# A change to a kernel

A Trainium2 kernel in raw Bass. Each change is traced through the code before it is run; then its result is given, and at the end why.

## The inputs

From the reference program:

~~~python
kernel_name = 'mk_gnn_ffn_d1_gnn_r8_54e299'
~~~

The reference program's inputs, by name, type and shape:

~~~text
x: float32 [1250, 1024]
src: int32 [40000]
dst: int32 [40000]
L0_gnn_rms_w: float32 [1024]
L0_gnn_W_down: float32 [1024, 256]
L0_gnn_Wl: float32 [256, 256]
L0_gnn_Wr: float32 [256, 256]
L0_gnn_att: float32 [4, 64]
L0_gnn_W_up: float32 [256, 1024]
L0_ffn_Wq: float32 [512, 1024]
L0_ffn_keys: float32 [4, 128, 2, 64]
L0_ffn_down_embed: float32 [2048, 1024]
L0_ffn_up_embed: float32 [2048, 1024]
L0_ffn_Wg: float32 [512, 1024]
L0_ffn_Wu: float32 [512, 1024]
L0_ffn_Wd: float32 [1024, 512]
~~~

## The kernel

This version passes the check below. Parts that the changes do not touch are left out, as marked.

~~~python
from contextlib import ExitStack
import concourse.bass as bass
from concourse import mybir
F32 = mybir.dt.float32
BF16 = mybir.dt.bfloat16
I32 = mybir.dt.int32
U32 = mybir.dt.uint32
ALU = mybir.AluOpType
ACT = mybir.ActivationFunctionType
AX = mybir.AxisListType
P = 128
BIG = 3.0e38
def gnn_then_peer_ffn(nc, x, src, dst, rms_w, w_down, w_l, w_r, att, w_up, wq_t, keys_t, down_t, up, wg_t, wu_t,
                      wd_t, out):
    N, D = x.shape
    HID = w_down.shape[1]
    HEADS, HD = att.shape
    NT = -(-N // P)
    LAST = N - (NT - 1) * P
    KD = D // P
    KH = HID // P
    T = 8
    HT = T // 2
    CH = T * P
    NCH = src.shape[0] // CH
    MAXV = NT * NCH + 2
    ROW = HID + HEADS
    SLOT = HD + 1
    NG = NT // 2
    GT = 2 * P
    QH = wq_t.shape[1] // (2 * HEADS)
    NK = keys_t.shape[3]
    TOP = 8
    INTER = wg_t.shape[1]
    KI = INTER // P
    NE = up.shape[0]
    NX = NE // NK
    QE = 4
    EB = NE // P // QE
    KEYP = 2 * HEADS
    assert KD * P == D and NG * 2 == NT and HEADS * HD == HID and NK == P and QH * 2 == P
    with ExitStack() as ctx:
        def sb(name, shape, dt=F32):
            return ctx.enter_context(nc.sbuf_tensor(name, shape, dt))
        def sem(name):
            return ctx.enter_context(nc.semaphore(name))
        xs = sb("xs", [P, NT, D])
        acc_all = sb("acc_all", [P, NT + 1, HEADS, SLOT])
        wup_s = sb("wup_s", [P, KH, D])
        ident = sb("ident", [P, P])
        ident_b = sb("ident_b", [P, P], BF16)
        iota_row = sb("iota_row", [P, P])
        iota_part = sb("iota_part", [P, 1])
        win_base = sb("win_base", [P, NT + 1])
        win_node = sb("win_node", [P, NT + 1])
        stats = sb("stats", [P, NT, 2, 6])
        meanvar = sb("meanvar", [P, NT, 2])
        nrm = sb("nrm", [P, 4, NT])
        pace_act = sb("pace_act", [P, 1])
        pace_dve = sb("pace_dve", [P, 1])
        pace_pool = sb("pace_pool", [P, 2], I32)
        zero_pool = sb("zero_pool", [P, 1], I32)
        WS = KD * INTER
        slot = [sb("slot0", [P, WS]), sb("slot1", [P, WS])]
        keys_s = sb("keys_s", [P, HEADS, 2, NK])
        wq_s = slot[0][:].rearrange("p (k n) -> p k n", k=KD)
        wg_s = slot[1][:].rearrange("p (k n) -> p k n", k=KD)
        AR = 27 * 1024
        arena = sb("arena", [P, AR])
        at = [0]
        def carve(n, dt=F32):
            w = n if dt != BF16 else n // 2
            v = arena[:, at[0]:at[0] + w]
            at[0] += w
            assert at[0] <= AR, at[0]
            return v if dt == F32 else v.bitcast(dt)
        xr3 = carve((NT + 1) * 3 * HID, BF16).rearrange("p (t s n) -> p t s n", t=NT + 1, s=3)
        att_b = carve(KH * HEADS).rearrange("p (k h) -> p k h", k=KH)
        dcol = carve(NCH * T)
        m_all = carve((NT + 1) * HEADS).rearrange("p (t h) -> p t h", t=NT + 1)
        visits = carve(2 * MAXV, I32).rearrange("p (a v) -> p a v", a=2)
        n_pairs = carve(2, I32)
        g_at = at[0]
        xla = carve(NT * ROW).rearrange("p (t n) -> p t n", t=NT)
        xl, al = xla[:, :, 0:HID], xla[:, :, HID:ROW]
        xr = carve(NT * HID).rearrange("p (t n) -> p t n", t=NT)
        s_at = at[0]
        wdn_s = carve(KD * HID).rearrange("p (k n) -> p k n", k=KD)
        wlr_s = carve(KH * 2 * HID).rearrange("p (k n) -> p k n", k=KH)
        zt = carve(KH * GT).rearrange("p (k c) -> p k c", k=KH)
        assert at[0] - s_at >= NT * HID
        s_res = arena[:, s_at:s_at + NT * HID].rearrange("p (t n) -> p t n", t=NT)
        rms_s = carve(KD)
        att_s = carve(HID)
        att2_s = carve(HID)
        dst_i = carve(NCH * T, I32)
        m_self = carve(NT * HEADS, BF16)
        e_self = carve(NT * HEADS)
# ... lines 99 to 102 left out
        visits_n = carve(MAXV)
        chunk_up = carve(NCH * T)
        chunk_dn = carve(NCH * T)
        assert WS >= 4 * D
        xn = slot[1][:, 0:2 * D].rearrange("p (i d) -> p i d", i=2)
        xnt = slot[1][:, 2 * D:4 * D].rearrange("p (k c) -> p k c", k=KD)
        visits_f = slot[1][:, 0:3 * MAXV].rearrange("p (a v) -> p a v", a=3)
        tmp320 = slot[1][:, 3 * MAXV:3 * MAXV + 2 * NCH * T].rearrange("p (a n) -> p a n", a=2)
        at[0] = g_at
        gath = carve(T * ROW).rearrange("p (t n) -> p t n", t=T)
        msg = [carve(T * HID).rearrange("p (t n) -> p t n", t=T) for _ in range(2)]
        wgt = carve(T * HEADS * SLOT).rearrange("p (t n) -> p t n", t=T)
        relu_t = carve(T * HID).rearrange("p (b n) -> p b n", b=2)
        oh_e = carve(T * P).rearrange("p (t n) -> p t n", t=T)
        oh_d = [carve(CH, BF16) for _ in range(2)]
        mask = carve(CH, BF16)
        drow = carve(CH, I32)
        idx = carve(T, I32)
        score_r = carve(2 * HEADS * HT * P, BF16).rearrange("p (b n) -> p b n", b=2)
        fold = carve(HEADS * HT * P, BF16).rearrange("p (h n) -> p h n", h=HEADS)
        dcol_c = [carve(T) for _ in range(2)]
        al_c = carve(T * HEADS)
        e_e = [carve(T * HEADS) for _ in range(2)]
        e_b = carve(T * HEADS, BF16)
        z_e = carve(T * HEADS)
        cmax = carve(HEADS)
        m_w = carve(HEADS, BF16)
# ... lines 130 to 138 left out
        f_at = at[0]
        o_s = carve(2 * HID).rearrange("p (i n) -> p i n", i=2)
        o_t = carve(KH * GT).rearrange("p (k c) -> p k c", k=KH)
        rden = carve(2 * HEADS).rearrange("p (i h) -> p i h", i=2)
# ... lines 143 to 148 left out
        COMP = 2 * HEADS * NK + 2 * HEADS * NX + 1
# ... lines 150 to 171 left out
        def parts(c):
            a, b = HEADS * NK, HEADS * NX
            return (c[:, 0:a].rearrange("p (h n) -> p h n", h=HEADS),
                    c[:, a:2 * a].rearrange("p (h n) -> p h n", h=HEADS),
                    c[:, 2 * a:2 * a + b].rearrange("p (h n) -> p h n", h=HEADS),
                    c[:, 2 * a + b:2 * a + 2 * b].rearrange("p (h n) -> p h n", h=HEADS),
                    c[:, COMP - 1:COMP])
        ps = ctx.enter_context(nc.psum_tensor("ps", [P, 8, 512], F32))
        def banks(a, n=1):
            return ps[:, a:a + n, :].rearrange("p b n -> p (b n)")
        xl_dram = nc.dram_tensor("xl_rows", (NT * P, ROW), F32, kind="Internal").ap()
        comp_dram = nc.dram_tensor("comp_rows", (NT, P, COMP), F32, kind="Internal").ap()
# ... lines 184 to 199 left out
        attb_zero = sem("attb_zero")
        attb_in = sem("attb_in")
        xl_out = sem("xl_out")
        bnd_ready = sem("bnd_ready")
        bnd_ps = sem("bnd_ps")
        sz_ready = sem("sz_ready")
        sp_ready = sem("sp_ready")
        tab_ready = sem("tab_ready")
        drow_in = sem("drow_in")
        idx_in = sem("idx_in")
        drow_free = sem("drow_free")
        idx_free = sem("idx_free")
        idx_seen = sem("idx_seen")
        g_in = [sem("g_in_a"), sem("g_in_b")]
        g_free = [sem("g_free_a"), sem("g_free_b")]
        ohd_ready = sem("ohd_ready")
        mask_ready = sem("mask_ready")
        mw_ready = sem("mw_ready")
        xre_ps = [sem("xre_ps_a"), sem("xre_ps_b")]
        msg_ready = [sem("msg_ready_a"), sem("msg_ready_b")]
        turn_ps = [sem("turn_ps_a"), sem("turn_ps_b")]
        relu_ready = [sem("relu_ready_a"), sem("relu_ready_b")]
        e_ps = sem("e_ps")
# ... lines 223 to 225 left out
        bc_copied = sem("bc_copied")
        fold_done = sem("fold_done")
        m_ready = sem("m_ready")
        me_ps = sem("me_ps")
# ... lines 230 to 273 left out
        yx_added = sem("yx_added")
        out_done = sem("out_done")
        block = ctx.enter_context(nc.Block())
        def phase(eng, n):
            eng.drain()
            eng.sem_inc(phase_done, 1)
            eng.wait_ge(phase_done, 5 * n)
        def run_visits(eng, front, both, last):
            later = eng.value_load(n_pairs[0:1, 1:2], min_val=NT // 2 - 1, max_val=MAXV // 2 - 2)
            front(0, 0)
            with eng.Fori(0, later) as i:
                both(1, 2 * i + 1, 2 * i)
                both(0, 2 * i + 2, 2 * i + 1)
            both(1, 2 * later + 1, 2 * later)
            last(2 * later + 1)
        def window_of(eng, v):
            return eng.value_load(visits[0:1, 0, bass.ds(v, 1)], min_val=0, max_val=NT)
        def chunk_of(eng, v):
            return eng.value_load(visits[0:1, 1, bass.ds(v, 1)], min_val=0, max_val=NCH - 1)
        @block.sync
        def _(sp):
            sp.dma_start(xs[:, 0:NT - 1, :], x[0:(NT - 1) * P, :].rearrange("(t p) d -> p t d", p=P)).then_inc(x_in, 16)
            sp.wait_ge(x_pad0, 1)
            sp.dma_start(xs[0:LAST, NT - 1, :], x[(NT - 1) * P:N, :]).then_inc(x_tail, 16)
            sp.dma_start(wdn_s, w_down.rearrange("(k p) n -> p k n", p=P)).then_inc(gw_in, 16)
            sp.dma_start(rms_s, rms_w).then_inc(gw_in, 16)
            sp.dma_start(wlr_s[:, :, 0:HID], w_l.rearrange("(k p) n -> p k n", p=P)).then_inc(gw_in, 16)
            sp.dma_start(wlr_s[:, :, HID:2 * HID], w_r.rearrange("(k p) n -> p k n", p=P)).then_inc(gw_in, 16)
            sp.dma_start(att_s, att.rearrange("(o h) d -> o (h d)", o=1).broadcast_to((P, HID))).then_inc(ew_in, 16)
            sp.dma_start(dst_i.rearrange("p (c t) -> p c t", t=T), dst.rearrange("(c p t) -> p c t", p=P, t=T)).then_inc(ew_in, 16)
            sp.wait_ge(attb_zero, 1)
# ... lines 305 to 310 left out
            sp.wait_ge(keys_zero, 1)
            for r in range(2):
                for a in range(2):
                    sp.dma_start(keys_s[QH * r:QH * r + QH, 2 * a:2 * a + 2, r, :],
                                 keys_t[:, a, r::2, :]).then_inc(fw_in, 16)
            sp.wait_ge(al_ready, 1)
            sp.dma_start(xl_dram.rearrange("(t p) n -> p t n", p=P), xla).then_inc(xl_out, 16)
            phase(sp, 1)
            sp.dma_start(wg_s, wg_t.rearrange("(k p) n -> p k n", p=P)).then_inc(fw_in, 16)
            def sp_front(par, v, before=None):
                c = chunk_of(sp, v)
                sp.wait_ge(idx_seen, v + 1)
                sp.wait_ge(idx_free, v + 1)
                sp.dma_start(idx, src[bass.ds(c * CH, CH)].rearrange("(p t) -> p t", t=T)).then_inc(idx_in, 16)
                sp.wait_ge(drow_free, v + 1)
                sp.dma_start(drow, dst[bass.ds(c * CH, CH)].rearrange("(o n) -> o n", o=1).broadcast_to((P, CH)))\
                    .then_inc(drow_in, 16)
            run_visits(sp, sp_front, sp_front, lambda v: None)
            phase(sp, 2)
            sp.dma_start(wu_s, wu_t.rearrange("(k p) n -> p k n", p=P)).then_inc(fw2_in, 16)
            sp.dma_start(wd_s, wd_t.rearrange("(k p) n -> p k n", p=P)).then_inc(fw2_in, 16)
            sp.wait_ge(fw2_in, 32)
            phase(sp, 3)
            with sp.Fori(0, NT) as t:
                sp.wait_ge(comp_ready, t + 1)
                sp.dma_start(comp_dram[bass.ds(t, 1), :, :].rearrange("o p n -> p (o n)"), comp).then_inc(comp_out, 16)
            sp.wait_ge(comp_out, 16 * NT + 16)
            phase(sp, 4)
            for q in range(QE):
                with sp.Fori(0, NG) as g:
                    for i in range(2):
                        sp.wait_ge(cmp_free, 2 * NG * q + 2 * g + i + 1)
                        sp.dma_start(cmp_in[:, i, :], comp_dram[bass.ds(2 * g + i, 1), :, :].rearrange("o p n -> p (o n)"))\
                            .then_inc(cmp_in_s[i], 16)
            sp.wait_ge(yx_added, NG * QE)
# ... lines 346 to 349 left out
        def _(pool):
            pool.memset(xs[:, NT - 1, :], 0.0).then_inc(x_pad0, 1)
            pool.memset(keys_s[:], 0.0).then_inc(keys_zero, 1)
            pool.memset(zero_pool[:], 0)
            pool.memset(att_b, 0.0).then_inc(attb_zero, 1)
            pool.memset(ident[:], 0.0).then_inc(const_ready, 1)
            pool.memset(ident_b[:], 0.0).then_inc(const_ready, 1)
            pool.wait_ge(const_ready, 2)
            for m in (ident, ident_b):
                pool.affine_select(out=m[:], in_=m[:], compare_op=ALU.not_equal, fill=1.0, base=0,
                                   pattern=[[-1, P]], channel_multiplier=1).then_inc(const_ready, 1)
            kw = dict(allow_small_or_imprecise_dtypes=True)
            pool.iota(iota_row[:], [[1, P]], base=0, channel_multiplier=0, **kw).then_inc(const_ready, 1)
            pool.iota(iota_part[:], [[0, 1]], base=0, channel_multiplier=1, **kw).then_inc(const_ready, 1)
            pool.iota(win_base[:], [[P, NT + 1]], base=0, channel_multiplier=0, **kw).then_inc(const_ready, 1)
            pool.iota(chunk_up.rearrange("p (c t) -> p c t", t=T), [[1, NCH], [0, T]], base=1, channel_multiplier=0, **kw)\
                .then_inc(const_ready, 1)
            pool.iota(chunk_dn.rearrange("p (c t) -> p c t", t=T), [[-1, NCH], [0, T]], base=NCH, channel_multiplier=0, **kw)\
                .then_inc(const_ready, 1)
            pool.iota(win_node[:], [[P, NT + 1]], base=0, channel_multiplier=1, **kw).then_inc(const_ready, 1)
            pool.iota(visits_n, [[1, MAXV]], base=0, channel_multiplier=0, **kw).then_inc(const_ready, 1)
            pool.wait_ge(const_ready, 11)
            pool.wait_ge(xl_out, 16)
            pool.sem_inc(idx_seen, 1)
            phase(pool, 1)
            def pool_front(par, v, before=None):
                for b in range(2):
                    if b == 0:
                        pool.wait_ge(idx_in, 16 * v + 16)
                    pool.wait_ge(g_free[b], v + 1)
                    pace = pool.tensor_tensor(pace_pool[:, b:b + 1], zero_pool[:], zero_pool[:], ALU.add)
                    if b == 1:
                        pace.then_inc(idx_seen, 1)
                    for t in range(b * HT, b * HT + HT):
                        pool.indirect_dma_start(gath[:, t, :], None, xl_dram[:, :],
                                                bass.IndirectOffsetOnAxis(ap=idx[:, t:t + 1], axis=0)).then_inc(g_in[b], 16)
            run_visits(pool, pool_front, pool_front, lambda v: None)
            for n in (2, 3, 4):
                phase(pool, n)
            def experts(q):
                b = q % 2
                pool.dma_start(slot[2 * b][:, :].rearrange("p (k n) -> p k n", k=KD),
                             down_t[:, q * EB * P:(q + 1) * EB * P].rearrange("(k p) n -> p k n", p=P)).then_inc(dw_in[b], 16)
                pool.dma_start(slot[2 * b + 1][:, :].rearrange("p (k n) -> p k n", k=EB),
                             up[q * EB * P:(q + 1) * EB * P, :].rearrange("(k p) n -> p k n", p=P)).then_inc(dw_in[b], 16)
            for q in range(QE):
                if q >= 2:
                    pool.wait_ge(yx_ps, NG * (q - 1))
                experts(q)
        @block.scalar
        def _(act):
            act.sem_inc(xnt_ready, 1)
            act.wait_ge(var_ready, 1)
            act.activation(nrm[:, 1, :], nrm[:, 0, :], ACT.Sqrt).then_inc(sd_ready, 1)
            act.wait_ge(var_ready, 2)
            act.activation(nrm[:, 3, :], nrm[:, 2, :], ACT.Sqrt).then_inc(sd_ready, 1)
            with act.Fori(0, NG) as g:
                act.wait_ge(xnt_ps, g + 1)
                act.activation(xnt.rearrange("p k c -> p (k c)"), banks(0, 4), ACT.Copy).then_inc(xnt_ready, 1)
            act.wait_ge(sz_ready, 1)
            act.activation(p_self, p_self, ACT.Exp).then_inc(sp_ready, 1)
            act.wait_ge(tab_ready, 1)
            phase(act, 1)
            for s in (*relu_ready, bc_copied, bc_copied):
                act.sem_inc(s, 1)
            def act_front(par, v):
                for b in range(2):
                    act.wait_ge(turn_ps[b], v + 1)
                    act.activation(relu_t[:, b, :], banks(2 * b, 2), ACT.Relu).then_inc(relu_ready[b], 1)
                act.wait_ge(e_ready, v + 1)
                act.activation(e_b, e_e[par], ACT.Copy).then_inc(eb_ready, 1)
                act.wait_ge(fold_done, v + 1)
                for k in range(2 * HEADS):
                    act.wait_ge(bc_ps, 8 * v + k + 1)
                    act.activation(score_r[:, k // HEADS, (k % HEADS) * HT * P:(k % HEADS + 1) * HT * P], banks(4 + k % 2), ACT.Copy)\
                        .then_inc(bc_copied, 1)
            def act_back(v):
                act.wait_ge(m_ready, v + 1)
                act.activation(m_s, m_d, ACT.Exp).then_inc(ms_ready, 1)
                act.wait_ge(z_ready, v + 1)
                act.activation(wgt.rearrange("p t (h s) -> p (t h) s", s=SLOT)[:, :, HD], z_e, ACT.Exp).then_inc(p_ready, 1)
            def act_both(par, v, before):
                act_back(before)
                act_front(par, v)
            run_visits(act, act_front, act_both, act_back)
            phase(act, 2)
            with act.Fori(0, NG) as g:
                act.wait_ge(ot_ps, g + 1)
                act.activation(o_t.rearrange("p k c -> p (k c)"), banks(0), ACT.Copy).then_inc(ot_ready, 1)
            act.wait_ge(var2_ready, 1)
            act.activation(nrm[:, 1, :], nrm[:, 0, :], ACT.Sqrt).then_inc(sd2_ready, 1)
            with act.Fori(0, NG) as g:
                act.wait_ge(ht_ps, g + 1)
                act.activation(pace_act[:], iota_part[:], ACT.Copy)
                act.activation(ht[:, :, bass.ds(g * GT, GT)], banks(0, 4).rearrange("p (k c) -> p k c", k=KD), ACT.Copy)
                act.drain()
                act.sem_inc(ht_ready, 1)
            phase(act, 3)
            act.sem_inc(qt_ready, 1)
            act.sem_inc(sim_ready, 2)
            with act.Fori(0, NG) as g:
                act.wait_ge(q_ps, g + 1)
# ... lines 452 to 466 left out
            phase(act, 4)
            act.sem_inc(st_ready, 1)
            act.sem_inc(sd_act, 1)
            for q in range(QE):
                with act.Fori(0, NG) as g:
# ... lines 472 to 476 left out
        def _(dve):
            dve.wait_ge(x_in, 16)
            dve.wait_ge(x_tail, 16)
            def all_stats():
                with dve.Fori(0, NT) as t:
                    for a in range(2):
                        dve.bn_stats(stats[:, bass.ds(t, 1), a, :].rearrange("p o s -> p (o s)"),
                                     xs[:, bass.ds(t, 1), a * 512:a * 512 + 512].rearrange("p o d -> p (o d)"))
                dve.drain()
                for t in range(NT):
                    dve.bn_aggr(meanvar[:, t, :], stats[:, t, :, :].rearrange("p a s -> p (a s)"))
                dve.drain()
            all_stats()
            dve.tensor_scalar(nrm[:, 0, :], meanvar[:, :, 1], 1e-5, None, ALU.add).then_inc(var_ready, 1)
            dve.wait_ge(sd_ready, 1)
            dve.reciprocal(nrm[:, 1, :], nrm[:, 1, :])
# ... lines 493 to 496 left out
            dve.drain()
            dve.tensor_scalar(nrm[:, 2, :], nrm[:, 2, :], 1e-6, None, ALU.add).then_inc(var_ready, 1)
            dve.wait_ge(gw_in, 64)
            for k in range(KD):
# ... lines 501 to 531 left out
            dve.drain()
            dve.tensor_scalar(al, e_self.rearrange("p (t h) -> p t h", t=NT), 0.2, None, ALU.mult).then_inc(al_ready, 1)
            for t in range(NT):
                dve.scalar_tensor_tensor(s_res[:, t, :].rearrange("p (h d) -> p h d", h=HEADS), acc_all[:, t, :, 0:HD], 0.0,
# ... lines 536 to 577 left out
            dve.wait_ge(bnd_ps, 1)
            dve.tensor_reduce(bnd_t[0:2 * NT, 0:1], ps[0:2 * NT, 7, 0:P], AX.X, ALU.max).then_inc(bnd_ready, 1)
            dve.wait_ge(bnd_ps, 2)
            r0 = bnd_r[0:1, :, :]
            dve.tensor_scalar(r0[:, 1, :], ps[0:1, 7, P:P + NT], 1.0, None, ALU.max)
            dve.tensor_scalar(r0[:, 0, :], ps[0:1, 7, P + NT:P + 2 * NT], -1.0, float(NCH), ALU.mult, ALU.add)
            dve.drain()
            dve.tensor_scalar(r0[:, 2, :], r0[:, 1, :], -1.0, None, ALU.add)
            dve.drain()
            dve.tensor_tensor(r0[:, 0, :], r0[:, 0, :], r0[:, 2, :], ALU.min)
# ... lines 588 to 610 left out
            dve.tensor_tensor(vf[:, 1, :], vf[:, 1, :], vf[:, 2, :], ALU.mult)
            dve.tensor_scalar(vf[:, 0, :], vf[:, 0, :], float(-NT), None, ALU.add)
            dve.drain()
            dve.tensor_tensor(vf[:, 0, :], vf[:, 0, :], vf[:, 2, :], ALU.mult)
            dve.tensor_scalar(r0[:, 4, 1:2], r0[:, 4, 0:1], 0.5, None, ALU.mult)
            dve.drain()
            dve.tensor_scalar(vf[:, 0, :], vf[:, 0, :], float(NT), None, ALU.add)
            dve.tensor_scalar(vf[:, 2, :], vn, 1.0, r0[:, 4, 1:2], ALU.add, ALU.is_le)
            dve.drain()
            dve.tensor_reduce(r0[:, 4, 2:3], vf[:, 2, :], AX.X, ALU.add)
            dve.tensor_copy(visits[0:1, :, :], vf[:, 0:2, :])
            dve.drain()
            dve.tensor_scalar(n_pairs[0:1, 1:2], r0[:, 4, 2:3], -1.0, None, ALU.add)
            dve.drain()
            dve.tensor_copy(n_pairs[0:1, 0:1], r0[:, 4, 2:3]).then_inc(tab_ready, 1)
            for s in (drow_free, idx_free, *g_free, fold_done):
                dve.sem_inc(s, 1)
            phase(dve, 1)
            def dve_one_hots(par, v):
                w, c = window_of(dve, v), chunk_of(dve, v)
                dve.wait_ge(drow_in, 16 * v + 16)
                dve.tensor_scalar(oh_d[par], drow, win_node[:, bass.ds(w, 1)], None, ALU.is_equal).then_inc(ohd_ready, 1)
                dve.tensor_scalar(dcol_c[par], dcol[:, bass.ds(c * T, T)], win_base[:, bass.ds(w, 1)], None, ALU.subtract)
                dve.drain()
                dve.sem_inc(drow_free, 1)
                dve.tensor_scalar(mask, oh_d[par], -1.0, BIG, ALU.add, ALU.mult).then_inc(mask_ready, 1)
            def dve_message(par, v, b):
                h = slice(b * HT, (b + 1) * HT)
                r = slice(b * HT * HEADS, (b + 1) * HT * HEADS)
                dve.wait_ge(g_in[b], 16 * HT * v + 16 * HT)
                dve.wait_ge(xre_ps[b], v + 1)
                dve.tensor_tensor(msg[par][:, h, :], gath[:, h, 0:HID], ps[:, 2 * b:2 * b + 2, :].rearrange("p b (t n) -> p (b t) n", t=2),
                                  ALU.add).then_inc(msg_ready[b], 1)
                dve.tensor_copy(al_c[:, r].rearrange("p (t h) -> p t h", t=HT), gath[:, h, HID:ROW])
                dve.drain()
                dve.sem_inc(g_free[b], 1)
                if b == 1:
                    dve.sem_inc(idx_free, 1)
            def dve_scores(par, v):
                dve.wait_ge(e_ps, v + 1)
                dve.tensor_tensor(e_e[par], al_c, ps[:, 6, 0:T * HEADS], ALU.add).then_inc(e_ready, 1)
            def dve_maxima(v):
                w = window_of(dve, v)
                m_wv = m_all[:, bass.ds(w, 1), :].rearrange("p o h -> p (o h)")
                n = HT * P
                dve.wait_ge(bc_copied, 8 * v + 10)
                dve.tensor_tensor(fold.rearrange("p h n -> p (h n)"), score_r[:, 0, :], score_r[:, 1, :], ALU.max)
                dve.drain()
                dve.sem_inc(fold_done, 1)
                for q in (2, 4):
                    dve.tensor_tensor(fold[:, :, 0:n // q], fold[:, :, 0:n // q], fold[:, :, n // q:2 * n // q], ALU.max)
                    dve.drain()
                dve.tensor_reduce(cmax, fold[:, :, 0:n // 4], AX.X, ALU.max)
                dve.drain()
                dve.tensor_tensor(m_n, cmax, m_wv, ALU.max)
                dve.drain()
                dve.tensor_copy(m_w, m_n).then_inc(mw_ready, 1)
                dve.tensor_tensor(m_d, m_wv, m_n, ALU.subtract).then_inc(m_ready, 1)
                dve.drain()
                dve.tensor_copy(m_wv, m_n)
            def dve_exponents(par, v):
                dve.wait_ge(me_ps, v + 1)
                dve.tensor_tensor(z_e, e_e[par], ps[:, 6, 64:64 + T * HEADS], ALU.subtract)
                dve.drain()
                dve.tensor_scalar(z_e, z_e, 80.0, None, ALU.min).then_inc(z_ready, 1)
            def dve_edge_hots(par):
                for t in range(T):
                    dve.tensor_scalar(oh_e[:, t, :], iota_row[:], dcol_c[par][:, t:t + 1], None, ALU.is_equal)
            def dve_weigh(par, v, b):
                h = slice(b * HT, (b + 1) * HT)
                wv = wgt[:, h, :].rearrange("p t (h s) -> p (t h) s", s=SLOT)
                if b == 0:
                    dve.wait_ge(p_ready, v + 1)
                dve.tensor_tensor(wv[:, :, 0:HD], msg[par][:, h, :].rearrange("p t (h d) -> p (t h) d", h=HEADS),
                                  wv[:, :, HD:SLOT].broadcast_to((P, HT * HEADS, HD)), ALU.mult).then_inc(wg_ready[b], 1)
            def dve_sums(v):
                w = window_of(dve, v)
                av = acc_all[:, bass.ds(w, 1), :, :].rearrange("p o h s -> p (o h) s")
                dve.wait_ge(ms_ready, v + 1)
                dve.tensor_tensor(av, av, m_s.rearrange("p (h o) -> p h o", o=1).broadcast_to((P, HEADS, SLOT)), ALU.mult)
                dve.drain()
                dve.wait_ge(sc_ps, v + 1)
                dve.tensor_tensor(av, av, ps[:, 7, 0:HEADS * SLOT].rearrange("p (h s) -> p h s", h=HEADS), ALU.add)
                dve.drain()
            def dve_front(par, v):
                dve_one_hots(par, v)
                dve_message(par, v, 0)
                dve_message(par, v, 1)
                dve_scores(par, v)
            def dve_both(par, v, before):
                dve_maxima(before)
                dve_one_hots(par, v)
                dve_exponents(1 - par, before)
                dve_edge_hots(1 - par)
                dve_message(par, v, 0)
                dve_weigh(1 - par, before, 0)
                dve_message(par, v, 1)
                dve_weigh(1 - par, before, 1)
                dve_scores(par, v)
                dve_sums(before)
            def dve_last(v):
                dve_maxima(v)
                dve_exponents(1, v)
                dve_edge_hots(1)
                dve_weigh(1, v, 0)
                dve_weigh(1, v, 1)
                dve_sums(v)
            run_visits(dve, dve_front, dve_both, dve_last)
            phase(dve, 2)
            with dve.Fori(0, NG) as g:
                t2 = bass.ds(2 * g, 2)
                dve.tensor_scalar(rden, acc_all[:, t2, :, HD], 1e-16, None, ALU.add)
                dve.drain()
                dve.reciprocal(rden, rden)
                dve.drain()
                for i in range(2):
                    dve.tensor_tensor(o_s[:, i, :].rearrange("p (h d) -> p h d", h=HEADS),
                                             acc_all[:, bass.ds(2 * g + i, 1), :, 0:HD].rearrange("p o h d -> p (o h) d"),
                                             rden[:, i, :].rearrange("p (h o) -> p h o", o=1).broadcast_to((P, HEADS, HD)), ALU.mult)
                for s in range(3):
# ... lines 731 to 737 left out
            all_stats()
            dve.tensor_scalar(nrm[:, 0, :], meanvar[:, :, 1], 1e-5, None, ALU.add).then_inc(var2_ready, 1)
            dve.wait_ge(sd2_ready, 1)
            dve.reciprocal(nrm[:, 3, :], nrm[:, 1, :])
            dve.drain()
            with dve.Fori(0, NG) as g:
                for i in range(2):
                    t = bass.ds(2 * g + i, 1)
                    if i == 0:
                        dve.wait_ge(ht_ready, g + 1)
# ... lines 748 to 750 left out
            phase(dve, 3)
            dve.sem_inc(sim_free, 2)
            dve.sem_inc(mlp_added, 1)
            dve.sem_inc(comp_out, 16)
            with dve.Fori(0, NG) as g:
                dve.wait_ge(silu_ready, g + 1)
# ... lines 757 to 876 left out
        def _(pe):
# ... lines 878 to 898 left out
            pe.wait_ge(bnd_ready, 1)
            pe.transpose(ps[0:2 * NT, 7, 0:P], bnd_p, ident[:]).then_inc(bnd_ps, 1)
            pe.wait_ge(bnd_ready, 2)
            pe.transpose(ps[0:1, 7, P:P + 2 * NT], bnd_t[0:2 * NT, 0:1], ident[0:2 * NT, 0:2 * NT]).then_inc(bnd_ps, 1)
            pe.wait_ge(tab_ready, 1)
            phase(pe, 1)
            def od(par, t):
                return oh_d[par].rearrange("p (e t) -> p t e", t=T)[:, t, :]
            def pe_destinations(par, v):
                w = window_of(pe, v)
                for b in range(2):
                    if b == 0:
                        pe.wait_ge(ohd_ready, v + 1)
                    pe.wait_ge(relu_ready[b], v + 1)
                    for t in range(HT):
                        for s in range(3):
                            last = pe.matmul(ps[:, 2 * b + t // 2, (t % 2) * HID:(t % 2 + 1) * HID], od(par, b * HT + t),
                                             xr3[:, bass.ds(w, 1), s, :].rearrange("p o n -> p (o n)"),
                                             start=(s == 0), stop=(s == 2))
                    last.then_inc(xre_ps[b], 1)
            def pe_turn(par, v, b):
                pe.wait_ge(msg_ready[b], v + 1)
                for k in range(KH):
                    for t in range(HT):
                        last = pe.transpose(ps[:, 2 * b + k, t * P:(t + 1) * P], msg[par][:, b * HT + t, k * P:(k + 1) * P], ident[:])
                last.then_inc(turn_ps[b], 1)
            def pe_scores(v):
                for b in range(2):
                    pe.wait_ge(relu_ready[b], v + 2)
                    for t in range(HT):
                        j = (b * HT + t) * HEADS
                        for k in range(KH):
                            a = (k * HT + t) * P
                            last = pe.matmul(ps[:, 6, j:j + HEADS], relu_t[:, b, a:a + P], att_b[:, k, :],
                                             start=(k == 0), stop=(k == KH - 1))
                last.then_inc(e_ps, 1)
                pe.wait_ge(mask_ready, v + 1)
                for b in range(2):
                    if b == 0:
                        pe.wait_ge(eb_ready, v + 1)
                    for h in range(HEADS):
                        k = b * HEADS + h
                        pe.wait_ge(bc_copied, 8 * v + k + 1)
                        o = banks(4 + k % 2)
                        pe.matmul(o.rearrange("p (t e) -> p t e", t=HT), ident_b[:],
                                  mask.rearrange("p (e t) -> p t e", t=T)[:, b * HT:(b + 1) * HT, :],
                                  start=True, stop=False, skip_group_check=True)
                        for t in range(HT):
                            j = (b * HT + t) * HEADS + h
                            last = pe.matmul(o[:, t * P:(t + 1) * P], e_b[:, j:j + 1].broadcast_to((P, P)), ident_b[:],
                                             start=False, stop=(t == HT - 1), skip_group_check=True)
                        last.then_inc(bc_ps, 1)
            def pe_maxima(par, v):
                pe.wait_ge(mw_ready, v + 1)
                for t in range(T):
                    j = 64 + t * HEADS
                    last = pe.matmul(ps[:, 6, j:j + HEADS], od(par, t), m_w, start=True, stop=True)
                last.then_inc(me_ps, 1)
            def pe_sums(v, b):
                pe.wait_ge(wg_ready[b], v + 1)
                for t in range(b * HT, (b + 1) * HT):
                    last = pe.matmul(ps[:, 7, 0:HEADS * SLOT], oh_e[:, t, :], wgt[:, t, :], start=(t == 0), stop=(t == T - 1))
                if b == 1:
                    last.then_inc(sc_ps, 1)
            def pe_front(par, v):
                pe_destinations(par, v)
                pe_turn(par, v, 0)
                pe_turn(par, v, 1)
                pe_scores(v)
            def pe_both(par, v, before):
                pe_maxima(1 - par, before)
                pe_destinations(par, v)
                pe_turn(par, v, 0)
                pe_sums(before, 0)
                pe_turn(par, v, 1)
                pe_sums(before, 1)
                pe_scores(v)
            def pe_last(v):
                pe_maxima(1, v)
                pe_sums(v, 0)
                pe_sums(v, 1)
            run_visits(pe, pe_front, pe_both, pe_last)
            phase(pe, 2)
            pe.wait_ge(fw_in, 7 * 16)
            with pe.Fori(0, NG) as g:
                pe.wait_ge(o_ready, g + 1)
# ... lines 985 to 996 left out
            pe.wait_ge(x1_ready, NG)
            pe.sem_inc(ht_ready, 1)
            with pe.Fori(0, NG) as g:
                pe.wait_ge(h_ready, g + 1)
# ... lines 1001 to 1006 left out
            with pe.Fori(0, NG) as g:
                hg = ht[:, :, bass.ds(g * GT, GT)]
                def turned(a, w, m):
                    for j in range(m):
                        for k in range(KD):
                            last = pe.matmul(banks(a, 2)[:, j * GT:(j + 1) * GT], w[:, k, j * P:(j + 1) * P], hg[:, k, :],
                                             start=(k == 0), stop=(k == KD - 1))
                    return last
# ... lines 1015 to 1060 left out
def kernel(x, src, dst, L0_gnn_rms_w, L0_gnn_W_down, L0_gnn_Wl, L0_gnn_Wr, L0_gnn_att, L0_gnn_W_up, L0_ffn_Wq,
# ... lines 1062 to 1088 left out
    args = [nc.dram_tensor(k, v.shape, mybir.dt.from_np(v.dtype), kind="ExternalInput").ap() for k, v in arrays.items()]
    out = nc.dram_tensor("out", x.shape, mybir.dt.float32, kind="ExternalOutput").ap()
# ... lines 1091 to 1094 left out
~~~

## The check

Each version is built for the chip and then run in the instruction-level simulator with its race detector on. The run must end, and the outputs must be finite and agree with the reference within bounds. A version can fail by a data race, a semaphore race, a deadlock, NaN or inf, wrong values, a read of memory that it has not written, or a refusal by the build. The simulator fills memory that was never written with NaN and refuses most reads of bytes that still belong to an earlier tile.

## Change 1, to the kernel above

~~~diff
--- before.py
+++ after.py
@@ -58,7 +58,7 @@
         nrm = sb("nrm", [P, 4, NT])
         pace_act = sb("pace_act", [P, 1])
         pace_dve = sb("pace_dve", [P, 1])
-        pace_pool = sb("pace_pool", [P, 2], I32)
+        pace_pool = sb("pace_pool", [P, 4], I32)
         zero_pool = sb("zero_pool", [P, 1], I32)
         WS = KD * INTER
         slot = [sb("slot0", [P, WS]), sb("slot1", [P, WS])]
@@ -109,7 +109,7 @@
         visits_f = slot[1][:, 0:3 * MAXV].rearrange("p (a v) -> p a v", a=3)
         tmp320 = slot[1][:, 3 * MAXV:3 * MAXV + 2 * NCH * T].rearrange("p (a n) -> p a n", a=2)
         at[0] = g_at
-        gath = carve(T * ROW).rearrange("p (t n) -> p t n", t=T)
+        gath = [carve(T * ROW).rearrange("p (t n) -> p t n", t=T) for _ in range(2)]
         msg = [carve(T * HID).rearrange("p (t n) -> p t n", t=T) for _ in range(2)]
         wgt = carve(T * HEADS * SLOT).rearrange("p (t n) -> p t n", t=T)
         relu_t = carve(T * HID).rearrange("p (b n) -> p b n", b=2)
@@ -117,7 +117,7 @@
         oh_d = [carve(CH, BF16) for _ in range(2)]
         mask = carve(CH, BF16)
         drow = carve(CH, I32)
-        idx = carve(T, I32)
+        idx = [carve(T, I32) for _ in range(2)]
         score_r = carve(2 * HEADS * HT * P, BF16).rearrange("p (b n) -> p b n", b=2)
         fold = carve(HEADS * HT * P, BF16).rearrange("p (h n) -> p h n", h=HEADS)
         dcol_c = [carve(T) for _ in range(2)]
@@ -206,11 +206,11 @@
         sp_ready = sem("sp_ready")
         tab_ready = sem("tab_ready")
         drow_in = sem("drow_in")
-        idx_in = sem("idx_in")
+        idx_in = [sem("idx_in_0"), sem("idx_in_1")]
         drow_free = sem("drow_free")
         idx_free = sem("idx_free")
         idx_seen = sem("idx_seen")
-        g_in = [sem("g_in_a"), sem("g_in_b")]
+        g_in = [[sem("g_in_0a"), sem("g_in_0b")], [sem("g_in_1a"), sem("g_in_1b")]]
         g_free = [sem("g_free_a"), sem("g_free_b")]
         ohd_ready = sem("ohd_ready")
         mask_ready = sem("mask_ready")
@@ -280,11 +280,11 @@
             eng.wait_ge(phase_done, 5 * n)
         def run_visits(eng, front, both, last):
             later = eng.value_load(n_pairs[0:1, 1:2], min_val=NT // 2 - 1, max_val=MAXV // 2 - 2)
-            front(0, 0)
+            front(0, 0, 0)
             with eng.Fori(0, later) as i:
-                both(1, 2 * i + 1, 2 * i)
-                both(0, 2 * i + 2, 2 * i + 1)
-            both(1, 2 * later + 1, 2 * later)
+                both(1, 2 * i + 1, i, 2 * i)
+                both(0, 2 * i + 2, i + 1, 2 * i + 1)
+            both(1, 2 * later + 1, later, 2 * later)
             last(2 * later + 1)
         def window_of(eng, v):
             return eng.value_load(visits[0:1, 0, bass.ds(v, 1)], min_val=0, max_val=NT)
@@ -317,11 +317,11 @@
             sp.dma_start(xl_dram.rearrange("(t p) n -> p t n", p=P), xla).then_inc(xl_out, 16)
             phase(sp, 1)
             sp.dma_start(wg_s, wg_t.rearrange("(k p) n -> p k n", p=P)).then_inc(fw_in, 16)
-            def sp_front(par, v, before=None):
+            def sp_front(par, v, n, before=None):
                 c = chunk_of(sp, v)
                 sp.wait_ge(idx_seen, v + 1)
                 sp.wait_ge(idx_free, v + 1)
-                sp.dma_start(idx, src[bass.ds(c * CH, CH)].rearrange("(p t) -> p t", t=T)).then_inc(idx_in, 16)
+                sp.dma_start(idx[par], src[bass.ds(c * CH, CH)].rearrange("(p t) -> p t", t=T)).then_inc(idx_in[par], 16)
                 sp.wait_ge(drow_free, v + 1)
                 sp.dma_start(drow, dst[bass.ds(c * CH, CH)].rearrange("(o n) -> o n", o=1).broadcast_to((P, CH)))\
                     .then_inc(drow_in, 16)
@@ -370,19 +370,19 @@
             pool.iota(visits_n, [[1, MAXV]], base=0, channel_multiplier=0, **kw).then_inc(const_ready, 1)
             pool.wait_ge(const_ready, 11)
             pool.wait_ge(xl_out, 16)
-            pool.sem_inc(idx_seen, 1)
+            pool.sem_inc(idx_seen, 2)
             phase(pool, 1)
-            def pool_front(par, v, before=None):
+            def pool_front(par, v, n, before=None):
                 for b in range(2):
                     if b == 0:
-                        pool.wait_ge(idx_in, 16 * v + 16)
+                        pool.wait_ge(idx_in[par], 16 * n + 16)
                     pool.wait_ge(g_free[b], v + 1)
-                    pace = pool.tensor_tensor(pace_pool[:, b:b + 1], zero_pool[:], zero_pool[:], ALU.add)
+                    pace = pool.tensor_tensor(pace_pool[:, 2 * par + b:2 * par + b + 1], zero_pool[:], zero_pool[:], ALU.add)
                     if b == 1:
                         pace.then_inc(idx_seen, 1)
                     for t in range(b * HT, b * HT + HT):
-                        pool.indirect_dma_start(gath[:, t, :], None, xl_dram[:, :],
-                                                bass.IndirectOffsetOnAxis(ap=idx[:, t:t + 1], axis=0)).then_inc(g_in[b], 16)
+                        pool.indirect_dma_start(gath[par][:, t, :], None, xl_dram[:, :],
+                                                bass.IndirectOffsetOnAxis(ap=idx[par][:, t:t + 1], axis=0)).then_inc(g_in[par][b], 16)
             run_visits(pool, pool_front, pool_front, lambda v: None)
             for n in (2, 3, 4):
                 phase(pool, n)
@@ -412,7 +412,7 @@
             phase(act, 1)
             for s in (*relu_ready, bc_copied, bc_copied):
                 act.sem_inc(s, 1)
-            def act_front(par, v):
+            def act_front(par, v, n):
                 for b in range(2):
                     act.wait_ge(turn_ps[b], v + 1)
                     act.activation(relu_t[:, b, :], banks(2 * b, 2), ACT.Relu).then_inc(relu_ready[b], 1)
@@ -428,9 +428,9 @@
                 act.activation(m_s, m_d, ACT.Exp).then_inc(ms_ready, 1)
                 act.wait_ge(z_ready, v + 1)
                 act.activation(wgt.rearrange("p t (h s) -> p (t h) s", s=SLOT)[:, :, HD], z_e, ACT.Exp).then_inc(p_ready, 1)
-            def act_both(par, v, before):
+            def act_both(par, v, n, before):
                 act_back(before)
-                act_front(par, v)
+                act_front(par, v, n)
             run_visits(act, act_front, act_both, act_back)
             phase(act, 2)
             with act.Fori(0, NG) as g:
@@ -623,7 +623,7 @@
             dve.tensor_scalar(n_pairs[0:1, 1:2], r0[:, 4, 2:3], -1.0, None, ALU.add)
             dve.drain()
             dve.tensor_copy(n_pairs[0:1, 0:1], r0[:, 4, 2:3]).then_inc(tab_ready, 1)
-            for s in (drow_free, idx_free, *g_free, fold_done):
+            for s in (drow_free, idx_free, idx_free, *g_free, *g_free, fold_done):
                 dve.sem_inc(s, 1)
             phase(dve, 1)
             def dve_one_hots(par, v):
@@ -633,15 +633,16 @@
                 dve.tensor_scalar(dcol_c[par], dcol[:, bass.ds(c * T, T)], win_base[:, bass.ds(w, 1)], None, ALU.subtract)
                 dve.drain()
                 dve.sem_inc(drow_free, 1)
+            def dve_mask(par, v):
                 dve.tensor_scalar(mask, oh_d[par], -1.0, BIG, ALU.add, ALU.mult).then_inc(mask_ready, 1)
-            def dve_message(par, v, b):
+            def dve_message(par, v, n, b):
                 h = slice(b * HT, (b + 1) * HT)
                 r = slice(b * HT * HEADS, (b + 1) * HT * HEADS)
-                dve.wait_ge(g_in[b], 16 * HT * v + 16 * HT)
+                dve.wait_ge(g_in[par][b], 16 * HT * n + 16 * HT)
                 dve.wait_ge(xre_ps[b], v + 1)
-                dve.tensor_tensor(msg[par][:, h, :], gath[:, h, 0:HID], ps[:, 2 * b:2 * b + 2, :].rearrange("p b (t n) -> p (b t) n", t=2),
+                dve.tensor_tensor(msg[par][:, h, :], gath[par][:, h, 0:HID], ps[:, 2 * b:2 * b + 2, :].rearrange("p b (t n) -> p (b t) n", t=2),
                                   ALU.add).then_inc(msg_ready[b], 1)
-                dve.tensor_copy(al_c[:, r].rearrange("p (t h) -> p t h", t=HT), gath[:, h, HID:ROW])
+                dve.tensor_copy(al_c[:, r].rearrange("p (t h) -> p t h", t=HT), gath[par][:, h, HID:ROW])
                 dve.drain()
                 dve.sem_inc(g_free[b], 1)
                 if b == 1:
@@ -692,19 +693,21 @@
                 dve.wait_ge(sc_ps, v + 1)
                 dve.tensor_tensor(av, av, ps[:, 7, 0:HEADS * SLOT].rearrange("p (h s) -> p h s", h=HEADS), ALU.add)
                 dve.drain()
-            def dve_front(par, v):
+            def dve_front(par, v, n):
                 dve_one_hots(par, v)
-                dve_message(par, v, 0)
-                dve_message(par, v, 1)
+                dve_message(par, v, n, 0)
+                dve_message(par, v, n, 1)
+                dve_mask(par, v)
                 dve_scores(par, v)
-            def dve_both(par, v, before):
+            def dve_both(par, v, n, before):
+                dve_one_hots(par, v)
                 dve_maxima(before)
-                dve_one_hots(par, v)
+                dve_message(par, v, n, 0)
+                dve_message(par, v, n, 1)
+                dve_mask(par, v)
                 dve_exponents(1 - par, before)
                 dve_edge_hots(1 - par)
-                dve_message(par, v, 0)
                 dve_weigh(1 - par, before, 0)
-                dve_message(par, v, 1)
                 dve_weigh(1 - par, before, 1)
                 dve_scores(par, v)
                 dve_sums(before)
@@ -932,6 +935,7 @@
                             last = pe.matmul(ps[:, 6, j:j + HEADS], relu_t[:, b, a:a + P], att_b[:, k, :],
                                              start=(k == 0), stop=(k == KH - 1))
                 last.then_inc(e_ps, 1)
+            def pe_score_rows(v):
                 pe.wait_ge(mask_ready, v + 1)
                 for b in range(2):
                     if b == 0:
@@ -960,19 +964,21 @@
                     last = pe.matmul(ps[:, 7, 0:HEADS * SLOT], oh_e[:, t, :], wgt[:, t, :], start=(t == 0), stop=(t == T - 1))
                 if b == 1:
                     last.then_inc(sc_ps, 1)
-            def pe_front(par, v):
+            def pe_front(par, v, n):
                 pe_destinations(par, v)
                 pe_turn(par, v, 0)
                 pe_turn(par, v, 1)
                 pe_scores(v)
-            def pe_both(par, v, before):
+                pe_score_rows(v)
+            def pe_both(par, v, n, before):
+                pe_destinations(par, v)
                 pe_maxima(1 - par, before)
-                pe_destinations(par, v)
                 pe_turn(par, v, 0)
+                pe_turn(par, v, 1)
+                pe_scores(v)
                 pe_sums(before, 0)
-                pe_turn(par, v, 1)
                 pe_sums(before, 1)
-                pe_scores(v)
+                pe_score_rows(v)
             def pe_last(v):
                 pe_maxima(1, v)
                 pe_sums(v, 0)
~~~

### Trace

1. The diff, in order.
- `pace_pool` grows from 2 to 4 int32 columns (8 bytes per partition).
- `gath` and `idx` become pairs, adding `T*ROW` plus `T` words to the arena.
- `idx_in` becomes two semaphores and `g_in` four.
- `run_visits` passes a third number `n`, the count within a parity.
- SP and Pool index `idx[par]`, `idx_in[par]`, `gath[par]` and `g_in[par][b]`.
- `idx_seen`, `idx_free` and both `g_free` start at 2.
- The mask write leaves `dve_one_hots` for `dve_mask`.
- `dve_both` becomes one-hots, maxima, messages 0 and 1, mask, exponents, edge hots, weigh 0 and 1, scores, sums.
- PE: `pe_score_rows` is split from `pe_scores`. `pe_both` becomes destinations, maxima, turns, scores (bank 6), sums (bank 7), score rows (banks 4, 5).

2. Space. `banks(2 * b, 2)` holds `HT*HID` = 1024, so HID is 256. `8 * v` is `2*HEADS`, so HEADS is 4 and ROW is 260. The growth is 2080 + 8 = 2088 words of an arena of 27648. The name `tmp320` suggests `NCH*T` = 320, and the printed sizes leave SBUF room for NT of about 10. On that basis `g_at` is 4224 + 8 + 320 + 44 + 804 + 2 = 5402. The old visit section is 2080+4096+2080+2048+1024+1024+512+1024+8+2048+1024 = 16968, plus about 166 of small tiles. With the growth this ends near 24624, about 3000 words (12 KB) free. Lines 130 to 138 and those after `f_at` are left out, so a later carve cannot be summed. The printed part fits.

3. Numbering. Front is par 0, v=0, n=0. Trip i=0 gives (1, v=1, n=0) and (0, v=2, n=1). Trip i=3 gives (1, 7, 3) and (0, 8, 4). The tail gives (1, 2*later+1, later). So v = 2n + par always. `idx_in[par]` receives 16 per visit of that parity and the wait is `16 * n + 16`. `g_in[par][b]` receives 4*16 = 64 and the wait is `16 * HT * n + 16 * HT` = 64n+64. The counts are exact.

4. Can a gather overwrite unread rows? Pool waits `g_free[b]` >= v+1. It starts at 2, and each message adds one after `dve.drain()`. For v=2 the wait is 3, so message 0 is done and `gath[0]` half b has been read. For v=1 the wait is 2, met at once, and `gath[1]` is a different buffer. At v=8 the wait is 9, which is messages 0 to 6. The increments to `g_in[par][b]` for v thus begin only after DVE passed its wait for v-2. No wait can be met by a neighbour's increments, the hazard the Trainium skill's DMA page describes for DMAs in flight that share one semaphore.

5. Can `idx[par]` change under a gather? SP waits `idx_free` >= v+1, which is message 1 of v-2, and that followed `g_in` for both halves, so all eight gathers have landed. `idx_seen` >= v+1 means the pace of v-2 completed after Pool passed `idx_in[par]`. The pace fires before the second four gathers, but `idx_free` covers those. Closed.

6. `drow`: SP waits `drow_free` >= v+1 with start 1, so the one-hots of v-1 are done and drained. `dve_one_hots(v)` now comes before `dve_maxima(v-1)`. From DVE, SP's v needs only messages of v-2 and one-hots of v-1, so the data can arrive.

7. Does the early one-hots overwrite a live `oh_d[par]`? Its last readers are PE destinations, PE maxima and the mask of v-2. `dve_exponents(v-2)`, inside `dve_both(v-1)`, waited `me_ps` >= v-1, and that follows those matmuls. The mask was DVE's own earlier read, and DVE drains between it and the one-hots of v. `dcol_c[par]` was last read by the edge hots of v-2, in the same earlier body, which drains after them.

8. `mask` has one buffer. `dve_mask(v)` follows `dve_maxima(v-1)`, whose wait `bc_copied` >= 8(v-1)+10 = 8v+2 requires all eight copies of v-1 beyond the two seeds, hence all matmuls that read the mask. The value of `oh_d[par]` that it reads was drained in `dve_one_hots`.

9. Bank 6 is the sharpest question. `dve_exponents(v-1)` reads columns 64 to 95, while `pe_scores(v)` writes columns 0 to 31 and now stands before the sums. The PSUM page says a PE write with a DVE read in one bank and quadrant collides even at disjoint columns. What holds PE? `pe_scores` first does `pe.wait_ge(relu_ready[b], v + 2)`. That increment comes from `act_front(v)`, which stands after `act_back(v-1)` and its `act.wait_ge(z_ready, v + 1)`, called with v-1. `z_ready` is attached to the `tensor_scalar` after the drain behind the bank 6 read. For v=1: exponents 0, `z_ready` 1, relu 1, `relu_ready` 3, then scores 1. The order is forced.

10. The other direction on bank 6: `pe_maxima` for v waits `mw_ready`, produced by `dve_maxima(v)`, after `dve_scores(v)` read bank 6. Banks 0 to 3: destinations of v wait `relu_ready[b]` >= v+1, the ACT read of v-1. Each turn waits `msg_ready[b]`, the DVE read. Bank 7: sums of v-1 wait `wg_ready`, issued by DVE after its sums of v-2.

11. Cycle search for a middle v.
- DVE one-hots release PE destinations.
- DVE maxima of v-1 need `bc_copied` from ACT's earlier front. They release PE maxima.
- Messages need only destinations and gathers.
- Exponents need PE maxima, which needs `mw_ready`, already given.
- ACT's back then gives `p_ready`, and its front takes the turns and does both relus.
- PE scores give `e_ps` before PE waits `wg_ready`. DVE weighs before it waits `e_ps`.
- `e_ready` gives `eb_ready`. `mask_ready` was given earlier, `fold_done` >= v+1 is met by maxima v-1, and PE sums precede the score rows.
- `dve_sums` takes `sc_ps`.

No edge points back. Front and last use the same producers.

12. Lost spacing. `dve_edge_hots` is now followed directly by `dve_weigh(..., 0)`, with no drained message between. PE reads `oh_e` after `wg_ready[0]`, attached to the later multiply. The pages give VectorE a strict FIFO and an engine-attached increment at completion. The page also says the next op does not start until the pipe empties; its exception is a read of a fresh result by the same engine, and the multiply does not read `oh_e`. `msg[1-par]` was written a body ago. The first scores write `e_e[0]`, and the one-hots drain precedes its next DVE read. `al_c` is drained in each message.

13. Shared single tiles. `wgt`: ACT's exponent for v-1 follows its `bc_ps` waits for v-1, which follow PE's sums of v-2. `relu_t`: ACT writes after `turn_ps` of v, and PE issued scores of v-1 earlier, with matmuls completing in order. `m_s` is rewritten only after `m_ready` of the next maxima, which follows `dve_sums`.

14. New bytes: every `gath[1][:, t, :]` has its own gather and `idx[1]` its own load before use. The older setup tiles under them end at phase 1, and Pool waited `xl_out`. Calls of `dve_message`, the fronts and the boths all carry `n`; the last functions need none.

15. Weighing. No printed line yields a fault. The riskiest new access is the PE write to bank 6 by `pe_scores(v)` ahead of the sums in the visit; the ACT chain through `z_ready` and `relu_ready` closes it. The remaining doubt is the left-out carving after `f_at`. The forecast is a pass.

Verdict before the run: it passes the check (chance of passing: 88 in 100).

### Result

The version passed the check.

## Why change 1 passed

A near version failed with a data race:

~~~text
RaceCondition: Single-core race (core 0)
WRITE(arena) without proper synchronization with prior op READ(arena) which is PE instruction #249, but this WRITE is only synchronized with PE instructions through #238.
Prior Instruction I-3212 :  PE Matmult wait:S[bc_copied]>=3 out=[dt.float32@ps_set+2048:[[4096, 128], [1, 512]]] in=[dt.bfloat16@arena_set+39668:[[55296, 128], [1, 4], [8, 128]], dt.bfloat16@ident_b_set:[[128, 128], [1, 128]]] start_tensor_calc=True stop_tensor_calc=False tile_size=(128, 128) tile_position=(0, 0) 
[cut]
~~~

From that version to this one:

~~~diff
--- before.py
+++ after.py
@@ -634,4 +634,5 @@
                 dve.drain()
                 dve.sem_inc(drow_free, 1)
+            def dve_mask(par, v):
                 dve.tensor_scalar(mask, oh_d[par], -1.0, BIG, ALU.add, ALU.mult).then_inc(mask_ready, 1)
             def dve_message(par, v, n, b):
@@ -697,4 +698,5 @@
                 dve_message(par, v, n, 0)
                 dve_message(par, v, n, 1)
+                dve_mask(par, v)
                 dve_scores(par, v)
             def dve_both(par, v, n, before):
@@ -703,4 +705,5 @@
                 dve_message(par, v, n, 0)
                 dve_message(par, v, n, 1)
+                dve_mask(par, v)
                 dve_exponents(1 - par, before)
                 dve_edge_hots(1 - par)
~~~

Moving `dve_one_hots(par, v)` ahead of `dve_maxima(before)` endangers the single `mask` tile. PE reads it for all eight score rows of a visit. The fill is safe because `dve_mask(par, v)` stands after `dve_maxima(before)`, whose `dve.wait_ge(bc_copied, 8 * v + 10)`, called with v-1, demands 8v+2: two seeds and all 8v earlier copies. Each copy follows a `bc_ps` increment on that row's last matmul, so every mask read of v-1 is over.

The near version filled `mask` inside `dve_one_hots`, before that wait. Its message names a PE Matmult with `wait:S[bc_copied]>=3`, output at `ps_set+2048`, input at `arena_set+39668`. That is v=0, k=2: bank 4, and word 19834 of the arena, where the printed carves put `mask`. The cut message does not print the write; it is likely the fill for v=1. DVE was ordered only through #238. Eleven matmuls separate #238 from #249: five for k=0, five for k=1, then this one. So #238 is likely the last matmul of `pe_scores(0)`, carrying `e_ps`, the last PE signal DVE had then waited on.

The rule, an engine's overwrite must be ordered after the last reader by a wait or an explicit drain, comes from the message and the code. In the kernel before the change, `dve_maxima(before)` preceded `dve_one_hots`, which protected the same fill.

The trace in hindsight. The forecast was right. Step 8 decided it: its 8v+2 is a condition the near version lacked. Step 15 ranks bank 6 as riskiest; step 9's chain for it holds, but the near run shows only the mask hazard.

Step 12 is false where it says "its exception is a read of a fresh result by the same engine": the VectorE page also says that a next op which is not held starts earlier. The edge-hot order then rests on the strict FIFO and on completion increments; on a chip, not run.

Step 2 took `NCH*T` = 320 from a name and NT about 10 from the SBUF room, both guesses; its `g_at` of 5402 gives mask word 19834, exactly the message's 39668 halved. The pass settles its doubt about the unseen carves.

To carry over. When a refill of a single-buffered tile moves to an earlier visit stage, check that it still follows a wait or an explicit drain proving that the previous visit's last reader finished; here `mask` stayed behind `dve_maxima` although the one-hots moved.
